# A change to a kernel

A Trainium2 kernel in Tile for eight cores. Each change is traced through the code before it is run; then its result is given, and at the end why.

## The inputs

From the reference program:

~~~python
kernel_name = 'mk_xattn_ffn_d1_seqx_r2_866993'
~~~

The reference program's inputs, by name, type and shape, before any split over the cores:

~~~text
x: bfloat16 [8, 512, 512]
ctx_1024: bfloat16 [8, 77, 512]
L0_xattn_Wq: bfloat16 [512, 512]
L0_xattn_bq: bfloat16 [512]
L0_xattn_Wk: bfloat16 [512, 512]
L0_xattn_bk: bfloat16 [512]
L0_xattn_Wv: bfloat16 [512, 512]
L0_xattn_bv: bfloat16 [512]
L0_ffn_W_qkv: bfloat16 [512, 1536]
L0_ffn_b_qkv: bfloat16 [1536]
L0_ffn_W_gate: bfloat16 [512, 8]
L0_ffn_b_gate: bfloat16 [8]
L0_ffn_W_experts: bfloat16 [8, 512, 512]
L0_ffn_b_experts: bfloat16 [8, 512]
~~~

## The kernel

This version passes the check below.

~~~python
import concourse.bass as bass
from concourse import mybir
from concourse.libnrt import (
    PhysicalAddress,
    get_dma_mask_from_physical,
    logical_to_physical_core_id,
)
from concourse.masks import make_identity
BF = mybir.dt.bfloat16
F32 = mybir.dt.float32
ACT = mybir.ActivationFunctionType
OP = mybir.AluOpType
AX = mybir.AxisListType
ENG = mybir.EngineType
GROUP = [list(range(8))]
CORES = ("core_a", "core_b", "hbm")
D, S, E, H, NE = 512, 512, 77, 16, 8
EPS = 1e-5
def input_shard_spec():
    return {"x": (CORES, None, None), "ctx_1024": (CORES, None, None), "L0_xattn_Wk": (CORES, None)}
BOUND = 60.0
def fallback(tc, nc, psum, wk, att, q2T, k2T, vaug, blk, ident, scale):
    qm = wk.tile([128, 128], BF, name="fqm", bufs=1)
    mx = wk.tile([128, 1], F32, name="fmx", bufs=1)
    pr = wk.tile([128, S], BF, name="fpr", bufs=1)
    pT = wk.tile([128, 4, 128], BF, name="fpT", bufs=1)
    ri = wk.tile([128, 1], F32, name="fri", bufs=1)
    with tc.For_i(0, 4, 1) as qt, tc.For_i(0, 4, 1) as g:
        for j in range(4):
            sc = psum.tile([128, S], F32, name="fsc", tag="sc")
            tp = psum.tile([128, 4, 128], BF, name="ftp", tag="po0")
            po = psum.tile([128, 33], F32, name="fpo", tag="po1")
            nc.vector.tensor_scalar(qm[:], q2T[:, bass.ds(g, 1), bass.ds(qt * 128, 128)].squeeze(1), blk[:, j : j + 1], None, OP.mult)
            nc.tensor.matmul(sc[:], qm[:], k2T[:, bass.ds(g, 1), :].squeeze(1), start=True, stop=True)
            nc.vector.tensor_reduce(mx[:], sc[:], axis=AX.X, op=OP.max)
            nc.vector.tensor_scalar(mx[:], mx[:], -scale, None, OP.mult)
            nc.scalar.activation(pr[:], sc[:], ACT.Exp, bias=mx[:], scale=scale)
            for kt in range(4):
                nc.tensor.transpose(tp[:, kt, :], pr[:, kt * 128 : (kt + 1) * 128], ident[:])
            nc.vector.tensor_copy(pT[:], tp[:])
            for kt in range(4):
                nc.tensor.matmul(
                    po[:], pT[:, kt, :], vaug[:, kt, bass.ds(g * 4 + j, 1), :].squeeze(1), start=(kt == 0), stop=(kt == 3)
                )
            nc.vector.reciprocal(ri[:], po[:, 32:33])
            nc.vector.tensor_scalar(
                att[:, bass.ds(qt, 1), bass.ds(g * 128 + j * 32, 32)].squeeze(1), po[:, 0:32], ri[:], None, OP.mult
            )
def kernel(tc, ins, outs):
    nc = tc.nc
    out = outs[0]
    x_d = ins["x"][0]
    ext_d = ins["ctx_1024"][0]
    def wt(ap):
        return ap.rearrange("(t p) f -> p t f", p=128)
    with (
        tc.sbuf_pool(name="const", bufs=1) as cst,
        tc.sbuf_pool(name="wts", bufs=1) as wp,
        tc.sbuf_pool(name="act", bufs=1) as ap_,
        tc.sbuf_pool(name="work", bufs=2) as wk,
        tc.sbuf_pool(name="es", bufs=3) as esp,
    ):
        x = ap_.tile([128, 4, D], BF, name="x")
        xr = wt(x_d)
        wq = wp.tile([128, 4, D], BF, name="wq")
        wks = wp.tile([64, D], BF, name="wks")
        ext = wp.tile([E, D], BF, name="ext")
        wv = wp.tile([128, 4, D], BF, name="wv")
        wqkv = wp.tile([128, 4, 3 * D], BF, name="wqkv")
        wg = wp.tile([128, 4, NE], BF, name="wg")
        we = wp.tile([128, NE, 4, D], BF, name="we")
        rows = wp.tile([12, 128], BF, name="rows")
        bvb = cst.tile([128, D], BF, name="bvb")
        bv2b = cst.tile([128, D], BF, name="bv2b")
        bgb = cst.tile([128, NE], BF, name="bgb")
        bex = cst.tile([NE, D], BF, name="bex")
        ident = cst.tile([128, 128], BF, name="ident")
        make_identity(nc, ident[:])
        nc.gpsimd.dma_start(out=rows[0:4, :], in_=ins["L0_xattn_bq"][:].rearrange("(a b) -> a b", b=128))
        wq_d = wt(ins["L0_xattn_Wq"][:, :])
        nc.sync.dma_start(out=wks[:], in_=ins["L0_xattn_Wk"][:, :])
        nc.scalar.dma_start(out=wq[:, 0, :], in_=wq_d[:, 0, :])
        for a in range(1, 4):
            nc.sync.dma_start(out=wq[:, a, :], in_=wq_d[:, a, :])
        for t in range(4):
            nc.sync.dma_start(out=x[:, t, :], in_=xr[:, t, :])
        nc.gpsimd.dma_start(out=rows[4:12, :], in_=ins["L0_ffn_b_qkv"][0 : 2 * D].rearrange("(a b) -> a b", b=128))
        nc.sync.dma_start(out=ext[:], in_=ext_d)
        nc.sync.dma_start(out=wv[:], in_=wt(ins["L0_xattn_Wv"][:, :]))
        zt = cst.tile([128, S], BF, name="zt")
        nc.vector.memset(zt[:], 0.0)
        negh = cst.tile([128, 4], F32, name="negh")
        nc.vector.memset(negh[:], -0.5)
        iota8 = cst.tile([128, NE], F32, name="iota8")
        nc.gpsimd.iota(iota8[:], pattern=[[1, NE]], base=0, channel_multiplier=0, allow_small_or_imprecise_dtypes=True)
        blk = cst.tile([128, 4], F32, name="blk")
        nc.gpsimd.memset(blk[:], 1.0)
        nc.gpsimd.affine_select(
            out=blk[:], in_=blk[:], pattern=[[-32, 4]], base=0, channel_multiplier=1, compare_op=OP.is_ge, fill=0.0
        )
        nc.gpsimd.affine_select(
            out=blk[:], in_=blk[:], pattern=[[32, 4]], base=31, channel_multiplier=-1, compare_op=OP.is_ge, fill=0.0
        )
        ones = cst.tile([128, 1], F32, name="ones")
        nc.gpsimd.memset(ones[:], 1.0)
        oneb = cst.tile([128, 1], BF, name="oneb")
        nc.gpsimd.memset(oneb[:], 1.0)
        mine = wp.tile([128, 5, 64], BF, name="mine")
        nc.gpsimd.memset(mine[:, 4, :], 0.0)
        every = wp.tile([128, 5, 8, 64], BF, name="every")
        vaug = ap_.tile([128, 4, H, 33], BF, name="vaug")
        nc.gpsimd.memset(vaug[:, :, :, 32:33], 1.0)
        dmy = cst.tile([128, 1], F32, name="dmy")
        xb = ap_.tile([128, 4, D], BF, name="xb", tag="xb")
        x1 = ap_.tile([128, 4, D], BF, name="x1")
        h = ap_.tile([128, 4, D], BF, name="h", tag="h")
        hT = ap_.tile([128, 4, S], BF, name="hT")
        h2 = ap_.tile([128, 4, D], BF, name="h2")
        h2T = ap_.tile([128, 4, S], BF, name="h2T")
        x1b = ap_.tile([128, 4, D], BF, name="x1b", tag="xb")
        att = ap_.tile([128, 4, D], BF, name="att", tag="vtok")
        q2T = ap_.tile([128, 4, S], BF, name="q2T", tag="qT")
        k2T = ap_.tile([128, 4, S], BF, name="k2T", tag="h")
        hs = ap_.tile([128, NE, 4, S], BF, name="hs", tag="hs")
        cb = ap_.tile([128, NE, S], BF, name="cb")
        cT = wk.tile([NE, 4, 128], BF, name="cT", bufs=1)
        flag = wk.tile([1, 1], mybir.dt.int32, name="flag", bufs=1)
        with tc.manual_schedule(engines={ENG.PE, ENG.Activation, ENG.DVE, ENG.Pool, ENG.SP}):
            with tc.psum_pool(name="psA", bufs=1) as psA:
                def tpt():
                    return psA.tile([128, 4, 128], BF, name="tp", tag="tp", bufs=2)
                def mmt():
                    return psA.tile([128, S], F32, name="mm", tag="mm", bufs=4)
                nc.scalar.activation(dmy[:], zt[:, 0:1], ACT.Exp)
                st = wk.tile([128, 4, 6], F32, name="st", bufs=1)
                mv = wk.tile([128, 4, 2], F32, name="mv", bufs=1)
                sd = wk.tile([128, 4], F32, name="sd", bufs=1)
                rs = wk.tile([128, 4], F32, name="rs", bufs=1)
                extT = wp.tile([128, 4, E], BF, name="extT")
                bT = cst.tile([128, 12], F32, name="bT")
                bqT = cst.tile([128, 4], BF, name="bqT")
                def bn(t):
                    nc.vector.bn_stats(st[:, t, :], x[:, t, :])
                def agg(t):
                    nc.vector.bn_aggr(mv[:, t, :], st[:, t, :])
                def rstd1(q):
                    nc.vector.tensor_scalar(sd[:, q], mv[:, q, 1], EPS, None, OP.add)
                    rstd(q)
                def rstd(q):
                    nc.gpsimd.tensor_tensor(rs[:, q], sd[:, q], negh[:, q], OP.pow)
                xs = wk.tile([128, 4], F32, name="xs", bufs=1)
                sq = wk.tile([128, 4], F32, name="sq", bufs=1)
                def sum3():
                    jk = wk.tile([128, D], BF, name="jk")
                    nc.scalar.activation(jk[:], x[:, 3, :], ACT.Copy, accum_out=xs[:, 3:4])
                def sq3():
                    jk = wk.tile([128, D], BF, name="jk")
                    nc.scalar.activation(
                        jk[:], x[:, 3, :], ACT.Square, bias=xs[:, 3:4], scale=-float(D), accum_out=sq[:, 3:4]
                    )
                def var3():
                    nc.vector.tensor_scalar(sd[:, 2:3], mv[:, 2, 1:2], EPS, None, OP.add)
                    nc.vector.tensor_scalar(mv[:, 3, 0:1], xs[:, 3:4], 1.0 / D, None, OP.mult)
                    nc.vector.tensor_scalar(sd[:, 3:4], sq[:, 3:4], 1.0 / D**3, EPS, OP.mult, OP.add)
                def norm(t):
                    nc.vector.tensor_scalar(
                        h[:, t, :], x[:, t, :], mv[:, t, 0:1], rs[:, t : t + 1], OP.subtract, OP.mult
                    )
                def warm(n, wu=None):
                    if wu is None:
                        wu = mmt()
                    for _ in range(n):
                        nc.tensor.matmul(wu[:], zt[:, :128], zt[:], start=True, stop=True)
                    return wu
                def transp(src, dstT, t, dve=False):
                    tp = tpt()
                    for c in range(4):
                        nc.tensor.transpose(tp[:, c, :], src[:, t, c * 128 : (c + 1) * 128], ident[:])
                    (nc.vector.tensor_copy if dve else nc.scalar.copy)(dstT[:, :, t * 128 : (t + 1) * 128], tp[:])
                warm(5)
                wqT = ap_.tile([128, 4, D], BF, name="wqT", tag="vtok")
                wkT = wp.tile([128, 4, 64], BF, name="wkT")
                vext = wk.tile([E, D], BF, name="vext", bufs=1)
                def wk_tr():
                    tp = tpt()
                    for hh in range(4):
                        nc.tensor.transpose(tp[:, hh, :64], wks[:, hh * 128 : (hh + 1) * 128], ident[:64, :64])
                    nc.scalar.copy(wkT[:], tp[:, :, :64])
                def wq_tr(a, dve=False):
                    tp = psA.tile([128, 4, 128], BF, name="tpm", tag="mm", bufs=4)
                    for hh in range(4):
                        nc.tensor.transpose(tp[:, hh, :], wq[:, a, hh * 128 : (hh + 1) * 128], ident[:])
                    (nc.vector.tensor_copy if dve else nc.scalar.copy)(wqT[:, :, a * 128 : (a + 1) * 128], tp[:])
                def v_tok(t, dve=False):
                    pv = mmt()
                    for a in range(4):
                        nc.tensor.matmul(
                            pv[:], hT[:, a, t * 128 : (t + 1) * 128], wv[:, a, :], start=(a == 0), stop=(a == 3)
                        )
                    (nc.vector.tensor_copy if dve else nc.scalar.copy)(vtok[:, t, :], pv[:])
                wk_tr()
                wq_tr(0)
                wq_tr(1, True)
                wq_tr(2)
                bn(0)
                agg(0)
                rstd1(slice(0, 1))
                wq_tr(3)
                tpb = psA.tile([128, 12], BF, name="tpb", tag="ss", bufs=2)
                nc.tensor.transpose(tpb[:, 0:4], rows[0:4, :], ident[:4, :4])
                nc.scalar.copy(bqT[:], tpb[:, 0:4])
                pb_ = psA.tile([1, 64], F32, name="pb_", tag="ss", bufs=2)
                for hh in range(4):
                    nc.tensor.matmul(pb_[:], bqT[:, hh : hh + 1], wkT[:, hh, :], start=(hh == 0), stop=(hh == 3))
                nc.scalar.copy(mine[0:1, 4, :], pb_[:])
                pm_ = psA.tile([128, 4, 64], F32, name="pm_", tag="ss", bufs=2)
                for a in range(4):
                    for hh in range(4):
                        nc.tensor.matmul(
                            pm_[:, a, :], wqT[:, hh, a * 128 : (a + 1) * 128], wkT[:, hh, :],
                            start=(hh == 0), stop=(hh == 3),
                        )
                nc.scalar.copy(mine[:, 0:4, :], pm_[:])
                vtok = ap_.tile([128, 4, D], BF, name="vtok", tag="vtok")
                with tc.collective(replica_groups=GROUP, shared_outs=[every[:]], sems=1) as cc0:
                    cc0.remote_dma_broadcast_einops(every[:], mine[:], remote_sem=cc0.sems[0], repeat="R p a j -> S p a R j")
                    bn(1)
                    agg(1)
                    rstd1(slice(1, 2))
                    norm(0)
                    warm(3)
                    sum3()
                    transp(h, hT, 0)
                    bn(2)
                    sq3()
                    agg(2)
                    norm(1)
                    tp = tpt()
                    for a in range(4):
                        nc.tensor.transpose(tp[:, a, :E], ext[:, a * 128 : (a + 1) * 128], ident[:E, :E])
                    nc.scalar.copy(extT[:], tp[:, :, :E])
                    v_tok(0)
                    transp(h, hT, 1, dve=True)
                    var3()
                    rstd(slice(2, 4))
                    norm(2)
                    norm(3)
                    tpb2 = psA.tile([128, 12], BF, name="tpb2", tag="ss", bufs=2)
                    nc.tensor.transpose(tpb2[:], rows[:], ident[:12, :12])
                    nc.scalar.copy(bT[:], tpb2[:])
                    pe_ = mmt()
                    for a in range(4):
                        nc.tensor.matmul(pe_[:E, :], extT[:, a, :], wv[:, a, :], start=(a == 0), stop=(a == 3))
                    nc.scalar.copy(vext[:], pe_[:E, :])
                    cc0.wait_inc(cc0.sems[0], 16, acquire=[every[:]])
                pbt = psA.tile([128, 4], F32, name="pbt", tag="ss", bufs=2)
                for c in range(4):
                    nc.tensor.matmul(
                        pbt[:, c : c + 1], every[0:1, 4, 2 * c : 2 * c + 2, :].rearrange("p r j -> p (r j)"), oneb[0:1, :], start=True, stop=True
                    )
                bpT = wk.tile([128, 4], F32, name="bpT", bufs=1)
                nc.vector.tensor_copy(bpT[:], pbt[:])
                fence = nc.dram_tensor("fence", [128, 4], F32)
                nc.sync.dma_start(out=fence[:, :], in_=bpT[:])
                nc.sync.dma_start(out=bvb[:], in_=ins["L0_xattn_bv"][:].partition_broadcast(128))
                wqkv_d = wt(ins["L0_ffn_W_qkv"][:, :])
                for j in (2, 1, 0):
                    nc.sync.dma_start(out=wqkv[:, :, j * D : (j + 1) * D], in_=wqkv_d[:, :, j * D : (j + 1) * D])
                nc.sync.dma_start(out=wg[:], in_=wt(ins["L0_ffn_W_gate"][:, :]))
                nc.sync.dma_start(out=bgb[:], in_=ins["L0_ffn_b_gate"][:].partition_broadcast(128))
                nc.sync.dma_start(out=bv2b[:], in_=ins["L0_ffn_b_qkv"][2 * D : 3 * D].partition_broadcast(128))
                nc.sync.dma_start(out=bex[:], in_=ins["L0_ffn_b_experts"][:, :])
                for e in range(NE):
                    nc.sync.dma_start(out=we[:, e], in_=wt(ins["L0_ffn_W_experts"][e]))
                pT = ap_.tile([128, 4, S], BF, name="pT", tag="qT")
                prod = ap_.tile([128, 4, S], BF, name="prod", tag="hs")
                def p_mm(c, i):
                    q = slice(256 * i, 256 * i + 256)
                    pp = mmt()
                    for a in range(4):
                        nc.tensor.matmul(
                            pp[:, :256], every[:, a, 2 * c : 2 * c + 2, :].rearrange("p r j -> p (r j)"), hT[:, a, q],
                            start=(a == 0), stop=(a == 3),
                        )
                    nc.scalar.activation(pT[:, c, q], pp[:, :256], ACT.Identity, bias=bpT[:, c : c + 1])
                    nc.vector.tensor_tensor(prod[:, c, q], pT[:, c, q], hT[:, c, q], OP.mult)
                nm = wk.tile([128, 4], F32, name="nm", bufs=1)
                ee = wk.tile([128, 4, E + 1], BF, name="ee", bufs=1)
                ssum = wk.tile([128, 4], F32, name="ssum", bufs=1)
                rr = wk.tile([128, 4], F32, name="rr", bufs=1)
                dg = wk.tile([128, 4, 128], BF, name="dg", bufs=1)
                eT = wk.tile([E, 4, 128], BF, name="eT", bufs=1)
                def s_mm(i):
                    ps = psA.tile([128, 2, E + 1], F32, name="ps_s", tag="ss", bufs=2)
                    for u in range(2):
                        q = slice((2 * i + u) * 128, (2 * i + u + 1) * 128)
                        for c in range(4):
                            nc.tensor.matmul(ps[:, u, :E], pT[:, c, q], extT[:, c, :], start=(c == 0), stop=(c == 3))
                    for u in range(2):
                        q = slice((2 * i + u) * 128, (2 * i + u + 1) * 128)
                        for c in range(4):
                            nc.tensor.matmul(
                                ps[:, u, E : E + 1], prod[:, c, q], oneb[:], start=(c == 0), stop=(c == 3)
                            )
                    nc.vector.tensor_reduce(nm[:, 2 * i : 2 * i + 2], ps[:], axis=AX.X, op=OP.max, negate=True)
                    return ps
                def exps(i, ps):
                    for u in range(2):
                        t = 2 * i + u
                        nc.scalar.activation(
                            ee[:, t, :], ps[:, u, :], ACT.Exp, bias=nm[:, t : t + 1], accum_out=ssum[:, t : t + 1]
                        )
                def e_tr(i, dve):
                    tp = tpt()
                    for t in (2 * i, 2 * i + 1):
                        nc.tensor.transpose(tp[:E, t % 2, :], ee[:, t, :E], ident[:])
                    (nc.vector.tensor_copy if dve else nc.scalar.copy)(eT[:, 2 * i : 2 * i + 2, :], tp[:E, 0:2, :])
                    for t in (2 * i, 2 * i + 1):
                        nc.vector.tensor_scalar(dg[:, t, :], ident[:], ee[:, t, E : E + 1], None, OP.mult)
                    nc.vector.reciprocal(rr[:, 2 * i : 2 * i + 2], ssum[:, 2 * i : 2 * i + 2])
                for t in range(4):
                    nc.gpsimd.tensor_tensor(xb[:, t, :], x[:, t, :], bvb[:], OP.add)
                p_mm(0, 0)
                transp(h, hT, 2)
                transp(h, hT, 3, dve=True)
                for c in range(1, 4):
                    p_mm(c, 0)
                p_mm(0, 1)
                p_mm(1, 1)
                ps0 = s_mm(0)
                p_mm(2, 1)
                exps(0, ps0)
                p_mm(3, 1)
                v_tok(1)
                e_tr(0, True)
                ps1 = s_mm(1)
                exps(1, ps1)
                lg = wk.tile([128, 4, NE], F32, name="lg", bufs=1)
                def x1_mm(t, px=None):
                    if px is None:
                        px = mmt()
                    nc.tensor.matmul(px[:], dg[:, t, :], vtok[:, t, :], start=True, stop=False)
                    nc.tensor.matmul(px[:], eT[:, t, :], vext[:], start=False, stop=True)
                    return px
                def x1_ev(t, px):
                    nc.vector.scalar_tensor_tensor(
                        x1[:, t, :], px[:], rr[:, t : t + 1], xb[:, t, :], OP.mult, OP.add,
                        accum_out=xs[:, t : t + 1],
                    )
                def x1_stat(t):
                    jk = wk.tile([128, D], BF, name="jk")
                    nc.scalar.activation(
                        jk[:], x1[:, t, :], ACT.Square, bias=xs[:, t : t + 1], scale=-float(D), accum_out=sq[:, t : t + 1]
                    )
                def x1_var(i):
                    q = slice(2 * i, 2 * i + 2)
                    nc.vector.tensor_scalar(sd[:, q], sq[:, q], 1.0 / D**3, EPS, OP.mult, OP.add)
                    rstd(q)
                    nc.vector.tensor_scalar(xs[:, q], xs[:, q], -1.0 / D, None, OP.mult)
                def x1_norm(t):
                    nc.vector.tensor_scalar(
                        h2[:, t, :], x1[:, t, :], xs[:, t : t + 1], rs[:, t : t + 1], OP.add, OP.mult
                    )
                def x1_bn(t):
                    nc.vector.bn_stats(st[:, t, :], x1[:, t, :])
                def x1_bn_norm(t):
                    nc.vector.tensor_scalar(
                        h2[:, t, :], x1[:, t, :], mv[:, t, 0:1], rs[:, t : t + 1], OP.subtract, OP.mult
                    )
                def gate_mm(i):
                    pg = psA.tile([128, 2, NE], F32, name="pg", tag="ss", bufs=2)
                    for t in (2 * i, 2 * i + 1):
                        for a in range(4):
                            nc.tensor.matmul(
                                pg[:, t % 2, :], h2T[:, a, t * 128 : (t + 1) * 128], wg[:, a, :],
                                start=(a == 0), stop=(a == 3),
                            )
                    return pg
                def gate_ev(i, pg):
                    nc.vector.tensor_tensor(
                        lg[:, 2 * i : 2 * i + 2, :], pg[:], bgb[:].unsqueeze(1).to_broadcast([128, 2, NE]), OP.add
                    )
                def v_ops(pool, t, eng):
                    cell = {}
                    def mm(a):
                        if a == 0:
                            cell["pv"] = pool.tile(
                                [128, D], F32, name="pv2", tag="mm" if pool is psA else "pm", bufs=4 if pool is psA else 2
                            )
                        nc.tensor.matmul(
                            cell["pv"][:], h2T[:, a, t * 128 : (t + 1) * 128], wqkv[:, a, 2 * D :],
                            start=(a == 0), stop=(a == 3),
                        )
                        if a == 3:
                            src = cell["pv"][:].rearrange("p (h d) -> p h d", d=32)
                            if eng is nc.scalar:
                                eng.copy(vaug[:, t, :, 0:32], src)
                            else:
                                eng.tensor_copy(vaug[:, t, :, 0:32], src)
                    return [(lambda a=a: mm(a)) for a in range(4)]
                mq = wk.tile([128, 2, 4], F32, name="mq", bufs=1)
                def qk_ops(pool, c, j, lo=0, hi=S):
                    cell = {}
                    def mm(a):
                        if a == 0:
                            cell["pq"] = pool.tile(
                                [128, S], F32, name="pq2", tag="mm" if pool is psA else "pm", bufs=4 if pool is psA else 2
                            )
                        pq = cell["pq"]
                        nc.tensor.matmul(
                            pq[:, lo:hi], wqkv[:, a, j * D + c * 128 : j * D + (c + 1) * 128], h2T[:, a, lo:hi],
                            start=(a == 0), stop=(a == 3),
                        )
                        if a == 3 and pool is not psA:
                            qk_ev(c, j, pq, lo, hi)
                    return cell, [(lambda a=a: mm(a)) for a in range(4)]
                def qk_ev_act(c, j, pq, lo, hi):
                    nc.scalar.activation(
                        (q2T, k2T)[j][:, c, lo:hi], pq[:, lo:hi], ACT.Identity, bias=bT[:, 4 + 4 * j + c : 5 + 4 * j + c]
                    )
                def qk_ev(c, j, pq, lo, hi):
                    nc.vector.tensor_scalar(
                        (q2T, k2T)[j][:, c, lo:hi], pq[:, lo:hi], bT[:, 4 + 4 * j + c : 5 + 4 * j + c], None, OP.add
                    )
                def qk_abs(c, j):
                    nc.vector.tensor_reduce(
                        mq[:, j, c : c + 1], (q2T, k2T)[j][:, c, :], axis=AX.X, op=OP.max, apply_absolute_value=True
                    )
                px = [x1_mm(0), x1_mm(1)]
                x1_ev(0, px[0])
                x1_stat(0)
                x1_ev(1, px[1])
                x1_stat(1)
                v_tok(2)
                e_tr(1, True)
                v_tok(3)
                px += [x1_mm(2), x1_mm(3)]
                x1_var(0)
                x1_norm(0)
                x1_norm(1)
                x1_ev(2, px[2])
                x1_ev(3, px[3])
                transp(h2, h2T, 0)
                x1_stat(2)
                x1_stat(3)
                transp(h2, h2T, 1, dve=True)
                for f in v_ops(psA, 0, nc.vector):
                    f()
                x1_var(1)
                for j in (1, 0):
                    cell, fs = qk_ops(psA, 0, j, 0, 256)
                    for f in fs:
                        f()
                    qk_ev_act(0, j, cell["pq"], 0, 256)
                x1_norm(2)
                x1_norm(3)
                vf = v_ops(psA, 1, nc.vector)
                for f in vf[:3]:
                    f()
                transp(h2, h2T, 2)
                transp(h2, h2T, 3, dve=True)
                vf[3]()
                cell, fs = qk_ops(psA, 0, 0, 256, 512)
                for f in fs:
                    f()
                qk_ev_act(0, 0, cell["pq"], 256, 512)
                pg0 = gate_mm(0)
                pg1 = gate_mm(1)
                gate_ev(0, pg0)
                gate_ev(1, pg1)
                for t in range(4):
                    nc.gpsimd.tensor_tensor(x1b[:, t, :], x1[:, t, :], bv2b[:], OP.add)
            m8 = wk.tile([128, 4, NE], F32, name="m8", bufs=1)
            i8 = wk.tile([128, 4, NE], mybir.dt.uint32, name="i8", bufs=1)
            i8f = wk.tile([128, 4, 2], F32, name="i8f", bufs=1)
            ge = wk.tile([128, 4, NE], F32, name="ge", bufs=1)
            gs = wk.tile([128, 4], F32, name="gs", bufs=1)
            k0 = wk.tile([128, 4, NE], F32, name="k0", bufs=1)
            k1 = wk.tile([128, 4, NE], F32, name="k1", bufs=1)
            comb = wk.tile([128, 4, NE], BF, name="comb", bufs=1)
            def gate_top():
                for t in range(4):
                    nc.vector.max(m8[:, t, :], lg[:, t, :])
                nc.vector.tensor_tensor(ge[:], lg[:], m8[:, :, 0:1].to_broadcast([128, 4, NE]), OP.subtract)
                for t in range(4):
                    nc.vector.max_index(i8[:, t, :], m8[:, t, :], lg[:, t, :])
                nc.vector.tensor_copy(i8f[:], i8[:, :, 0:2])
                iob = iota8[:].unsqueeze(1).to_broadcast([128, 4, NE])
                nc.vector.tensor_tensor(k0[:], iob, i8f[:, :, 0:1].to_broadcast([128, 4, NE]), OP.is_equal)
                nc.vector.tensor_tensor(k1[:], iob, i8f[:, :, 1:2].to_broadcast([128, 4, NE]), OP.is_equal)
                nc.vector.tensor_tensor(k0[:], k0[:], k1[:], OP.add)
            def gate_exp():
                nc.scalar.activation(ge[:], ge[:], ACT.Exp)
            def gate_comb():
                nc.vector.tensor_reduce(gs[:], ge[:], axis=AX.X, op=OP.add)
                nc.vector.reciprocal(gs[:], gs[:])
                nc.vector.tensor_tensor(k0[:], k0[:], ge[:], OP.mult)
                nc.vector.tensor_tensor(comb[:], k0[:], gs[:].unsqueeze(2).to_broadcast([128, 4, NE]), OP.mult)
            def gate_rest(pool):
                tp = pool.tile([128, 4, 128], BF, name="ctp", tag="pm", bufs=2)
                for t in range(4):
                    nc.tensor.transpose(tp[:NE, t, :], comb[:, t, :], ident[:])
                nc.vector.tensor_copy(cT[:], tp[:NE])
                cdram = nc.dram_tensor("cdram", [NE, S], BF)
                nc.sync.dma_start(out=cdram[:, :], in_=cT[:].rearrange("e t s -> e (t s)"))
                nc.sync.dma_start(
                    out=cb[:],
                    in_=cdram[:, :].rearrange("e s -> (e s)").partition_broadcast(128).rearrange("p (e s) -> p e s", e=NE),
                )
            def hs_ev(e):
                nc.vector.tensor_tensor(hs[:, e], h2T[:], cb[:, e, :].unsqueeze(1).to_broadcast([128, 4, S]), OP.mult)
            recv = [ap_.tile([128, 8, D], BF, name=f"recv{t}") for t in range(4)]
            stage = [ap_.tile([128, D], BF, name=f"stage{t}") for t in range(4)]
            scale = 1.0 / (32.0**0.5)
            with tc.psum_pool(name="psB", bufs=1, reuse_waits="tile") as psB:
                state = {"pm": {}}
                def moe_pm(t):
                    if t not in state["pm"]:
                        state["pm"][t] = psB.tile([128, D], F32, name="pm", tag="pm", bufs=2)
                    return state["pm"][t]
                def moe_ops(t, lo=0, hi=D):
                    def bias():
                        nc.tensor.matmul(moe_pm(t)[:, lo:hi], cT[:, t, :], bex[:, lo:hi], start=True, stop=False)
                    def mm(e, a):
                        nc.tensor.matmul(
                            moe_pm(t)[:, lo:hi], hs[:, e, a, t * 128 : (t + 1) * 128], we[:, e, a, lo:hi],
                            start=False, stop=(e == NE - 1 and a == 3),
                        )
                    return [bias] + [(lambda e=e, a=a: mm(e, a)) for e in range(NE) for a in range(4)]
                fill = qk_ops(psB, 0, 1, 256, 512)[1] + v_ops(psB, 2, nc.vector) + v_ops(psB, 3, nc.vector)
                for c in range(1, 4):
                    for j in (1, 0):
                        fill += qk_ops(psB, c, j)[1]
                def moe_ev(t):
                    nc.vector.tensor_tensor(stage[t][:], moe_pm(t)[:], x1b[:, t, :], OP.add)
                mark = []
                for t in range(2):
                    fill += moe_ops(t) + [lambda t=t: moe_ev(t)]
                    mark.append(len(fill))
                fill += moe_ops(2)
                done = [0]
                def filler(n):
                    for f in fill[done[0] : done[0] + n]:
                        f()
                    done[0] = min(len(fill), done[0] + n)
                def guard(pb_ap):
                    mp = wk.tile([128, 4], F32, name="mp", bufs=1)
                    mp4 = wk.tile([128, 4, 4], F32, name="mp4", bufs=1)
                    nc.vector.tensor_tensor(mp[:], mq[:, 0, :], mq[:, 1, :], OP.mult)
                    nc.vector.tensor_tensor(
                        mp4[:], mp[:].unsqueeze(2).to_broadcast([128, 4, 4]),
                        blk[:].unsqueeze(1).to_broadcast([128, 4, 4]), OP.mult,
                    )
                    pb = pb_ap
                    nc.tensor.matmul(
                        pb, ones[:], mp4[:].rearrange("p a b -> p (a b)"), start=False, stop=True, skip_group_check=True
                    )
                    fl = wk.tile([1, 1], F32, name="fl", bufs=1)
                    nc.vector.tensor_reduce(fl[:], pb, axis=AX.X, op=OP.max)
                    nc.vector.tensor_scalar(flag[:], fl[:], BOUND / scale, None, OP.is_le)
                po = None
                units = [(g, kt) for g in range(4) for kt in range(4)]
                pend = None
                HS = {4: (0,), 5: (1,), 6: (2,), 7: (3, 4), 8: (5,), 9: (6, 7)}
                ABS = {10: 0, 11: 1, 12: 2, 13: 3}
                FILL = [7, 6, 6, 6, 6, 6] + [6] * 10
                def av(g, kt, es, po, j0, j1):
                    for j in range(j0, j1):
                        for qt in range(4):
                            nc.tensor.matmul(
                                po[qt // 2][:, qt % 2, j, :], es[:, j, qt * 128 : (qt + 1) * 128],
                                vaug[:, kt, 4 * g + j, :],
                                start=(kt == 0 and j == 0 and qt % 2 == 0), stop=(kt == 3), skip_group_check=True,
                            )
                def po_ev(g, po):
                    for i in range(2):
                        ri = wk.tile([128, 2, 4], F32, name="ri")
                        nc.vector.reciprocal(ri[:], po[i][:, :, :, 32])
                        nc.vector.tensor_tensor(
                            att[:, 2 * i : 2 * i + 2, g * 128 : (g + 1) * 128].rearrange("p u (j d) -> p u j d", d=32),
                            po[i][:, :, :, 0:32], ri[:].unsqueeze(3).to_broadcast([128, 2, 4, 32]), OP.mult,
                        )
                for r, (g, kt) in enumerate(units):
                    sc = psB.tile([128, 4, S], F32, name="sc", tag="sc")
                    es = esp.tile([128, 4, S], BF, name="es")
                    for j in range(4):
                        nc.tensor.matmul(
                            sc[:, j, :], k2T[32 * j : 32 * j + 32, g, kt * 128 : (kt + 1) * 128],
                            q2T[32 * j : 32 * j + 32, g, :], start=True, stop=True,
                        )
                    for u in range(2):
                        nc.scalar.activation(
                            es[:, 2 * u : 2 * u + 2, :], sc[:, 2 * u : 2 * u + 2, :], ACT.Exp, scale=scale
                        )
                    if r == 0:
                        gate_top()
                        gate_exp()
                    if pend:
                        av(*pend, 2, 4)
                        if pend[1] == 3:
                            po_ev(pend[0], pend[3])
                    if kt == 0:
                        pot = [psB.tile([128, 280], F32, name=f"po{i}", tag=f"po{i}") for i in range(2)]
                        po = [p[:, :264].rearrange("p (u j d) -> p u j d", u=2, j=4) for p in pot]
                    if r == 1:
                        gate_rest(psB)
                    filler(FILL[r])
                    for e in HS.get(r, ()):
                        hs_ev(e)
                    if r == 0:
                        gate_comb()
                    if r in ABS:
                        qk_abs(ABS[r], 0)
                        qk_abs(ABS[r], 1)
                    if r == 14:
                        guard(pot[1][0:1, 264:280])
                    av(g, kt, es, po, 0, 2)
                    pend = (g, kt, es, po)
                av(*pend, 2, 4)
                po_ev(pend[0], pend[3])
                with tc.collective(replica_groups=GROUP, shared_outs=[r[:] for r in recv], sems=6) as cc:
                    def send(i, t, lo, hi):
                        if t < 2:
                            nc.vector.tensor_tensor(stage[t][:], stage[t][:], att[:, t, :], OP.add)
                        else:
                            nc.vector.tensor_tensor(stage[t][:, lo:hi], moe_pm(t)[:, lo:hi], x1b[:, t, lo:hi], OP.add)
                        rows_t = out[:, t * 128 : (t + 1) * 128, lo:hi].rearrange("r p d -> p r d")
                        for arm in tc.SwitchCoreId([ENG.Pool, ENG.SP], n=256):
                            me = arm.logical % 8
                            dst = logical_to_physical_core_id(arm.logical - me, arm.node_id_4, trn_type="TRN2")
                            if me:
                                pa = PhysicalAddress.from_phys(dst, node_id=arm.node_id_4)
                                cc.remote_dma(
                                    recv[t][:, me, lo:hi], stage[t][:, lo:hi], remote_sem=cc.sems[i], pid=pa.pnc,
                                    routing_id=pa.rid, dma_engine_mask=get_dma_mask_from_physical(arm.pa.phys, dst),
                                )
                            else:
                                cc.wait_entry_barrier(synchronizes=[recv[t][:, :, lo:hi]])
                                n = sum(
                                    get_dma_mask_from_physical(
                                        logical_to_physical_core_id(arm.logical + r, arm.node_id_4, trn_type="TRN2"), dst
                                    ).bit_count()
                                    for r in range(1, 8)
                                )
                                nc.sync.dma_start(out=rows_t[:, 0, :], in_=stage[t][:, lo:hi])
                                cc.wait_inc(cc.sems[i], n, acquire=[recv[t][:, :, lo:hi]])
                                nc.sync.dma_start(out=rows_t[:, 1:, :], in_=recv[t][:, 1:, lo:hi])
                    safe = nc.values_load(
                        flag[:], min_val=0, max_val=1,
                        skip_runtime_bounds_check_because="the flag is the result of a comparison",
                    )
                    with tc.If(safe < 1):
                        fallback(tc, nc, psB, wk, att, q2T, k2T, vaug, blk, ident, scale)
                    for t in (2, 3):
                        nc.gpsimd.tensor_tensor(x1b[:, t, :], att[:, t, :], x1b[:, t, :], OP.add)
                    for t in range(4):
                        if t < 2:
                            filler(max(0, mark[t] - done[0]))
                            send(t, t, 0, D)
                        elif t == 2:
                            filler(len(fill))
                            send(2, 2, 0, D)
                        else:
                            for k, (lo, hi) in enumerate(((0, 256), (256, 384), (384, 512))):
                                state["pm"].pop(3, None)
                                for f in moe_ops(3, lo, hi):
                                    f()
                                send(3 + k, 3, lo, hi)
~~~

## The check

Each version is built for the chip and then run in the instruction-level simulator with its race detector on. The run must end, and the outputs must be finite and agree with the reference within bounds. A version can fail by a data race, a semaphore race, a deadlock, NaN or inf, wrong values, a read of memory that it has not written, or a refusal by the build. The simulator fills memory that was never written with NaN and refuses most reads of bytes that still belong to an earlier tile. Tile gives a tile its slot at its first write; tiles of one tag take their slots in the order in which the code first writes them, while other ready work may be reordered; a deadlock over slots is found when the kernel is built. The race detector takes semaphore waits and drains, with what follows from them, as order. Queue order serves between TensorE's matmuls and transposes, except in the row-tile case below; on another engine it does not order a compute instruction's write after an earlier compute instruction's read, whatever the distance. It also counts as data races, when nothing orders them, two engines on one PSUM bank and 32-partition quadrant, reads included; two matmuls from different row tiles of one tiling mode into one bank and quadrant; and two Pool instructions in which different Q7 cores both read or both write the same 16 partitions, the cores being counted from each operand's start partition. A wait on an engine's compute instruction covers its earlier compute instructions. Most reads of SBUF or PSUM bytes last written under another tensor's name are refused, padding included.

## Change 1, to the kernel above

~~~diff
--- before.py
+++ after.py
@@ -201,14 +201,14 @@
                 wk_tr()
                 wq_tr(0)
                 wq_tr(1, True)
+                tpb = psA.tile([128, 12], BF, name="tpb", tag="ss", bufs=2)
+                nc.tensor.transpose(tpb[:, 0:4], rows[0:4, :], ident[:4, :4])
+                nc.vector.tensor_copy(bqT[:], tpb[:, 0:4])
                 wq_tr(2)
                 bn(0)
                 agg(0)
                 rstd1(slice(0, 1))
                 wq_tr(3)
-                tpb = psA.tile([128, 12], BF, name="tpb", tag="ss", bufs=2)
-                nc.tensor.transpose(tpb[:, 0:4], rows[0:4, :], ident[:4, :4])
-                nc.scalar.copy(bqT[:], tpb[:, 0:4])
                 pb_ = psA.tile([1, 64], F32, name="pb_", tag="ss", bufs=2)
                 for hh in range(4):
                     nc.tensor.matmul(pb_[:], bqT[:, hh : hh + 1], wkT[:, hh, :], start=(hh == 0), stop=(hh == 3))
@@ -240,9 +240,9 @@
                         nc.tensor.transpose(tp[:, a, :E], ext[:, a * 128 : (a + 1) * 128], ident[:E, :E])
                     nc.scalar.copy(extT[:], tp[:, :, :E])
                     v_tok(0)
-                    transp(h, hT, 1, dve=True)
                     var3()
                     rstd(slice(2, 4))
+                    transp(h, hT, 1, dve=True)
                     norm(2)
                     norm(3)
                     tpb2 = psA.tile([128, 12], BF, name="tpb2", tag="ss", bufs=2)
@@ -310,13 +310,13 @@
                         nc.scalar.activation(
                             ee[:, t, :], ps[:, u, :], ACT.Exp, bias=nm[:, t : t + 1], accum_out=ssum[:, t : t + 1]
                         )
-                def e_tr(i, dve):
+                def e_tr(i, eng):
                     tp = tpt()
                     for t in (2 * i, 2 * i + 1):
                         nc.tensor.transpose(tp[:E, t % 2, :], ee[:, t, :E], ident[:])
-                    (nc.vector.tensor_copy if dve else nc.scalar.copy)(eT[:, 2 * i : 2 * i + 2, :], tp[:E, 0:2, :])
+                    nc.vector.tensor_copy(eT[:, 2 * i : 2 * i + 2, :], tp[:E, 0:2, :])
                     for t in (2 * i, 2 * i + 1):
-                        nc.vector.tensor_scalar(dg[:, t, :], ident[:], ee[:, t, E : E + 1], None, OP.mult)
+                        eng.tensor_scalar(dg[:, t, :], ident[:], ee[:, t, E : E + 1], None, OP.mult)
                     nc.vector.reciprocal(rr[:, 2 * i : 2 * i + 2], ssum[:, 2 * i : 2 * i + 2])
                 for t in range(4):
                     nc.gpsimd.tensor_tensor(xb[:, t, :], x[:, t, :], bvb[:], OP.add)
@@ -332,7 +332,7 @@
                 exps(0, ps0)
                 p_mm(3, 1)
                 v_tok(1)
-                e_tr(0, True)
+                e_tr(0, nc.vector)
                 ps1 = s_mm(1)
                 exps(1, ps1)
                 lg = wk.tile([128, 4, NE], F32, name="lg", bufs=1)
@@ -431,8 +431,8 @@
                 x1_stat(0)
                 x1_ev(1, px[1])
                 x1_stat(1)
-                v_tok(2)
-                e_tr(1, True)
+                v_tok(2, dve=True)
+                e_tr(1, nc.gpsimd)
                 v_tok(3)
                 px += [x1_mm(2), x1_mm(3)]
                 x1_var(0)
@@ -444,9 +444,9 @@
                 x1_stat(2)
                 x1_stat(3)
                 transp(h2, h2T, 1, dve=True)
+                x1_var(1)
                 for f in v_ops(psA, 0, nc.vector):
                     f()
-                x1_var(1)
                 for j in (1, 0):
                     cell, fs = qk_ops(psA, 0, j, 0, 256)
                     for f in fs:
@@ -455,10 +455,11 @@
                 x1_norm(2)
                 x1_norm(3)
                 vf = v_ops(psA, 1, nc.vector)
-                for f in vf[:3]:
+                for f in vf[:2]:
                     f()
                 transp(h2, h2T, 2)
                 transp(h2, h2T, 3, dve=True)
+                vf[2]()
                 vf[3]()
                 cell, fs = qk_ops(psA, 0, 0, 256, 512)
                 for f in fs:
@@ -563,7 +564,7 @@
                 pend = None
                 HS = {4: (0,), 5: (1,), 6: (2,), 7: (3, 4), 8: (5,), 9: (6, 7)}
                 ABS = {10: 0, 11: 1, 12: 2, 13: 3}
-                FILL = [7, 6, 6, 6, 6, 6] + [6] * 10
+                FILL = [9, 6, 6, 6, 6, 6] + [6] * 10
                 def av(g, kt, es, po, j0, j1):
                     for j in range(j0, j1):
                         for qt in range(4):
@@ -603,8 +604,11 @@
                         pot = [psB.tile([128, 280], F32, name=f"po{i}", tag=f"po{i}") for i in range(2)]
                         po = [p[:, :264].rearrange("p (u j d) -> p u j d", u=2, j=4) for p in pot]
                     if r == 1:
+                        filler(4)
                         gate_rest(psB)
-                    filler(FILL[r])
+                        filler(FILL[r] - 4)
+                    else:
+                        filler(FILL[r])
                     for e in HS.get(r, ()):
                         hs_ev(e)
                     if r == 0:
~~~

### Trace

1. Hunks, in order.
 - H1: `tpb` (tag "ss") and its transpose move between `wq_tr(1, True)` and `wq_tr(2)`; the copy to `bqT` goes from ScalarE to VectorE.
 - H2: `var3()` and `rstd(slice(2, 4))` move ahead of `transp(h, hT, 1, dve=True)`.
 - H3: `e_tr` takes `eng`; the `eT` copy is always VectorE, and the `dg` products run on `eng`.
 - H4: the call `e_tr(0, nc.vector)`.
 - H5: `v_tok(2, dve=True)` and `e_tr(1, nc.gpsimd)`.
 - H6: `x1_var(1)` moves before the `v_ops(psA, 0, ...)` loop.
 - H7: `vf[:2]` before the transposes, `vf[2]()` and `vf[3]()` after.
 - H8: `FILL[0]` goes from 7 to 9.
 - H9: at r == 1, `filler(4)`, `gate_rest(psB)`, `filler(FILL[r] - 4)`.

2. H1. Is anything read before its write? `rows[0:4, :]` is loaded by the first gpsimd DMA and `ident` by `make_identity`, both earlier in the code. VectorE may read bf16 from PSUM, and `bqT` is in SBUF. `tpb` stays the first "ss" tile, before `pb_` and `pm_`. The consumer `pb_` matmul still follows the copy. Tags tp 2, mm 4 and ss 2 still make 8 banks. Nothing is left open here.

3. H2. `var3` reads `mv[:, 2, 1]`, `xs[:, 3]` and `sq[:, 3]`, written by `agg(2)`, `sum3()` and `sq3()`, all written earlier. Can VectorE waiting on `sq3` form a cycle? ScalarE reaches `sq3` after the `transp(h, hT, 0)` copy, which needs `norm(0)`, issued earlier on VectorE. No edge returns to the moved `transp`, whose PE work needs only `norm(1)`. The order of tp tiles is unchanged.

4. H3 and H5, the operands. `eng.tensor_scalar(dg[:, t, :], ident[:], ee[:, t, E : E + 1], None, OP.mult)` on gpsimd touches SBUF only, so the Trainium skill's ban on PSUM for that engine is respected. The pointer scalar is bf16 at element 78t + 77, which is 2-byte aligned. The Trainium skill states that VectorE reads such a scalar at its own dtype; for GpSimd it does not say, so a small doubt stays. All operands start at partition 0, so each Q7 core keeps its own 16 partitions.

5. H3 and H5, order. The Pool products write `dg[:, 2]` and `dg[:, 3]`, while `x1_mm(0)` and `x1_mm(1)` read `dg[:, 0]` and `dg[:, 1]`. `x1_mm(2)` follows the writes in the code, so Tile gives it the wait. On Pool these sit before the `rstd` of `x1_var(0)` and wait only for `exps(1)`, issued earlier on ScalarE.

6. H5, slots. The mm sequence is px0, px1, pv(2), pv(3), px2, px3 over 4 slots. The px2 and px3 slots are freed by `x1_ev(0)` and `x1_ev(1)`, which precede the pv(2) copy on VectorE. That copy waits for PE work needing no later VectorE instruction. No cycle forms.

7. H6. `x1_var(1)` reads `sq[:, 2:4]` from `x1_stat(2)` and `x1_stat(3)`, already written above it. The update of `xs` after the ScalarE bias reads is a WAR that Tile tracks, with the same pair as before. The v copy merely comes later.

8. H7. `vf[0]` and `vf[1]` open a group in an mm bank, and the transposes go to tp banks, so the clearing of bits, which acts on one 2 KiB bank, cannot reach the open sum. `vf[2]` and `vf[3]` read `h2T[:, a, 128:256]`, written by `transp(h2, h2T, 1, dve=True)`. This closes.

9. H8 and H9, the pm slots. `fill` starts with 4 qk ops (0-3), 4 for v token 2 (4-7) and 4 for v token 3 (8-11). At r = 0, 9 ops run, up to op 8, which opens the third pm tile. At r = 1, `filler(4)` runs ops 9-12: token 3 finishes and is copied out, and op 12 opens the fourth tile. `ctp` is the fifth pm tile with bufs=2, and takes the third's slot, whose evacuation is already issued. The open fourth sum has its own bank. No deadlock.

10. H8, early data needs. Does the larger count break any consumer of `fill`, or any producer that `fill` relies on? `k2T[:, 0, 256:512]`, `vaug` tokens 2 and 3 and the c = 1..3 projections (ops 12-35) are all issued no later than before. Those closers do not cover the MoE ops, which read what `hs_ev` writes.

11. MoE index. 12 + 3*2*4 = 36, so op 36 is the bias matmul and `mm(e, a)` of t = 0 is op 37 + 4e + a. After the filler of unit r, 9 + 6r ops have run. Inside a unit, `filler(...)` stands before `for e in HS.get(r, ()): hs_ev(e)`.
 - r = 5: ops through 38, e0 a0 and a1; hs[0] was issued at r = 4. Good.
 - r = 6: ops 39-44, the rest of e0 and all of e1; hs[1] was issued at r = 5. Good.
 - r = 7: ops 45-50. Ops 45-48 are e2, issued at r = 6. Ops 49 and 50 are e3 with a = 0 and 1, but `HS` has `7: (3, 4)`, issued only after this filler.
 - r = 8: ops 51-56, the rest of e3 and e4; both were issued at r = 7.
 - r = 9: ops 57-62. Ops 57-60 are e5, from r = 8; ops 61 and 62 are e6, and `9: (6, 7)` again comes after.
 With 7 in `FILL[0]`, r = 7 ended at op 48 and r = 9 at op 60, exactly the last ops of e2 and e5. The old constant was tight, and two more ops cross both edges.

12. Can order be rescued? Op 49 is `nc.tensor.matmul(..., hs[:, 3, 0, 0:128], ...)`. In code order no write of `hs[:, 3]` precedes it, so Tile has no RAW edge to give; `hs_ev(3)` afterwards becomes a WAR and must wait for the matmul. Rescheduling cannot swap them.

13. What bytes are these? The slot tag "hs" earlier held `prod`, 4*512*2 = 4096 bytes per partition. `hs[:, 3]` starts at 3*4096 = 12288, beyond `prod`, in a region that no printed line has written. The read is of never-written memory, filled with NaN, feeding `moe_pm(0)`, `stage[0]` and `out`.

14. Weighing. The early read at r = 7 holds on every schedule, and the one at r = 9 repeats it. NaN in the output would only be its consequence. The bf16 scalar on GpSimd is a lesser doubt about the build. The forecast is that the version fails by a matmul reading `hs[:, 3]` before anything has written it.

Verdict before the run: it reads memory that it has not written, or goes out of bounds (chance of passing: 4 in 100).

### Result

The version read memory that it had not written, or went out of bounds.

~~~text
concourse.bass_interp.WorkerFailure: Worker process crashed during simulation: 1 (exit code 1), 2 (exit code 1), 3 (exit code 1), 4 (exit code 1), 5 (exit code 1), 6 (exit code 1), 7 (exit code 1), 8 (exit code 1)
Worker 1 raised RuntimeError: Attempt to read data for sbuf tensor hs_170 (id: 40) accessed memory that's uninitialized
(The other workers' errors are in this exception's `raised`, and on stderr.)
~~~

## Trying a fix

Step 11 found this: `hs_170` is the tile `hs`, read uninitialized on workers 1 to 8, first by op 49 at r = 7. A repair can end unit 7 at 49 ops and unit 9 at 61; two fewer ops at r = 7 give both and keep the 9.

~~~diff
--- before.py
+++ after.py
@@ -565,5 +565,5 @@
                 HS = {4: (0,), 5: (1,), 6: (2,), 7: (3, 4), 8: (5,), 9: (6, 7)}
                 ABS = {10: 0, 11: 1, 12: 2, 13: 3}
-                FILL = [9, 6, 6, 6, 6, 6] + [6] * 10
+                FILL = [9, 6, 6, 6, 6, 6, 6, 4] + [6] * 8
                 def av(g, kt, es, po, j0, j1):
                     for j in range(j0, j1):
~~~

The totals become 45, 49, 55 and 61 after units 6 to 9, so every MoE matmul follows its `hs_ev`, and from unit 7 on the totals equal the passing version's. The list keeps 16 entries. The early units and the order of pm slots stay as the simulated build had them. What remains is a fault that the crash hid, perhaps a race or the bf16 scalar on Pool, and that looks unlikely. Chance of passing: 90 in 100.

The patched version passed the check.

The pass confirms that 4 ops at r = 7 close both early reads; the hunks were not tested singly, and the patched version was not run on a chip. The printed message gives the uninitialized read for worker 1 only; for workers 2 to 8 it gives exit code 1, and it names neither op nor unit, which come from the count in step 11. The totals 49 and 61 are upper limits, and they hold only while `hs_ev` stands after the unit's filler and `HS` is unchanged. It cures the fault: each product now precedes its matmul in code order. Given up is the two-op head start from unit 7 on; units 0 to 6 keep it. Another place, untried, is the `hs_ev` loop, which could stand before the unit's filler.

## Why change 1 failed

The deciding rule comes from the check: a matmul's read of memory that nothing has written is refused. Tile can order a read only after a write that precedes it in the code. Before the change, `FILL[0]` = 7 protected these lines, since units 7 and 9 ended at ops 48 and 60. A chip would be harmed too (not run): by code order the matmul would consume whatever bytes lie there, and the product would come after it.

The trace in hindsight. Step 11 decided it, and its op ranges recount correctly. Step 3 is false in "whose PE work needs only `norm(1)`": the third `tp` tile of that stretch after `wk_tr`'s also waits for the slot freed by ScalarE's copy of `transp(h, hT, 0)`, and it queues behind `v_tok(0)`. Those lie earlier, so its conclusion stands. The doubt in step 4 over the bf16 scalar on GpSimd is settled for the build and simulator: the patched version keeps it and passes.

To carry over. When the number of filler ops per unit changes, recount the cumulative op index against the table that schedules the producers, and check at each unit whether the producer is issued before or after that unit's filler.
